# Early activation-table warm-up in the attention setup, and a new step order for the second attention layer

A Trainium2 kernel in raw Bass, reviewed for correctness before it was run.

## The reference

~~~python
import numpy as np
import jax
import jax.numpy as jnp
def _softmax(x, axis=-1):
    return jax.nn.softmax(x, axis=axis)
def _gelu(x):
    return jax.nn.gelu(x, approximate=True)
def _silu(x):
    return jax.nn.silu(x)
def _sigmoid(x):
    return jax.nn.sigmoid(x)
def _layernorm(x, axis=-1, eps=1e-05):
    m = jnp.mean(x, axis=axis, keepdims=True)
    v = jnp.var(x, axis=axis, keepdims=True)
    return (x - m) / jnp.sqrt(v + eps)
def _scatter_add(tgt, idx, src, axis=0):
    return tgt.at[idx].add(src)
def _segment_sum(src, seg, n):
    return jax.ops.segment_sum(src, seg, n)
kernel_name = 'mk_flamingo_gated_d2_seqx_r4_bbfdb1'
def setup_inputs(seed: int=0):
    np.random.seed(seed)
    _w = jnp.asarray
    def _rec_inputs():
        import jax
        import jax.numpy as jnp
        _rk = jax.random.key(seed)
        x = -0.0002928 + 1 * jax.random.normal(jax.random.fold_in(_rk, 1), (16, 256, 256), jnp.float32)
        _lenS = 256 - jax.random.randint(jax.random.fold_in(_rk, 7), (16,), 0, max(1, 256 // 4) + 1, jnp.int32)
        _lenS2 = 77 - jax.random.randint(jax.random.fold_in(_rk, 8), (16,), 0, max(1, 77 // 4) + 1, jnp.int32)
        _ctx_1024P = jax.random.normal(jax.random.fold_in(_rk, 11), (16, 16, 256), jnp.float32)
        _ctx_1024c = jax.random.dirichlet(jax.random.fold_in(_rk, 511), 0.3 * jnp.ones((16,), jnp.float32), (16, 77))
        _ctx_1024t = jnp.einsum('bsk,bkd->bsd', _ctx_1024c, _ctx_1024P)
        _ctx_1024t = _ctx_1024t * jax.lax.rsqrt(jnp.mean(jnp.square(_ctx_1024t)) + 1e-12) * 0.953939
        ctx_1024 = -0.000191848 + 0.999787 * (_ctx_1024t + 0.3 * jax.random.normal(jax.random.fold_in(_rk, 611), (16, 77, 256), jnp.float32))
        _g = jax.random.normal(jax.random.fold_in(_rk, 9001), (2, 2), jnp.float32)
        _g = jnp.sign(_g) * jnp.maximum(jnp.abs(_g), 1.0) + (_g == 0) * 1.0
        g_xattn = _g[0]
        g_ffn = _g[1]
        return (x, ctx_1024, g_xattn, g_ffn)
    x, ctx_1024, g_xattn, g_ffn = _rec_inputs()
    def _L0_xattn_setup():
        import jax, jax.numpy as jnp
        import numpy as np
        D_MODEL = 256
        NUM_HEADS = 16
        DEPTH = D_MODEL // NUM_HEADS
        key = jax.random.key(seed)
        ks = jax.random.split(key, 10)
        B, T, C = (2, 512, 768)
        s = 1.0 / np.sqrt(D_MODEL)
        inp = {'x': jax.random.normal(ks[0], (B, T, D_MODEL), dtype=jnp.float32), 'context': jax.random.normal(ks[1], (B, C, D_MODEL), dtype=jnp.float32), 'Wq': jax.random.normal(ks[2], (D_MODEL, D_MODEL), dtype=jnp.float32) * s, 'bq': jnp.zeros((D_MODEL,), dtype=jnp.float32), 'Wk': jax.random.normal(ks[3], (D_MODEL, D_MODEL), dtype=jnp.float32) * s, 'bk': jnp.zeros((D_MODEL,), dtype=jnp.float32), 'Wv': jax.random.normal(ks[4], (D_MODEL, D_MODEL), dtype=jnp.float32) * s, 'bv': jnp.zeros((D_MODEL,), dtype=jnp.float32), 'Wo': jax.random.normal(ks[5], (D_MODEL, D_MODEL), dtype=jnp.float32) * s, 'bo': jnp.zeros((D_MODEL,), dtype=jnp.float32)}
        return inp
    _L0_xattn_all = _L0_xattn_setup()
    _L0_xattn_in = {k: v for k, v in _L0_xattn_all.items() if k in ('Wq', 'bq', 'Wk', 'bk', 'Wv', 'bv', 'Wo', 'bo')}
    del _L0_xattn_all
    def _L0_ffn_setup():
        import jax, jax.numpy as jnp
        import numpy as np
        BLOCK = 32
        W_BITS = 4
        ACT_BITS = 16
        def act_qdq(x):
            qmax = 2.0 ** (ACT_BITS - 1) - 1.0
            scale = jnp.maximum(jnp.max(jnp.abs(x)) / qmax, 1e-12)
            return jnp.clip(jnp.round(x / scale), -qmax - 1.0, qmax) * scale
        def fixed_qdq_u16(x):
            scale = 1.0 / 65536.0
            return jnp.clip(jnp.round(x / scale), 0.0, 65535.0) * scale
        def lpbq_dequant(w):
            O, I = w.shape
            qmax = 2.0 ** (W_BITS - 1) - 1.0
            wb = w.reshape(O, I // BLOCK, BLOCK)
            s = jnp.maximum(jnp.max(jnp.abs(wb), axis=-1, keepdims=True) / qmax, 1e-12)
            wq = jnp.clip(jnp.round(wb / s), -qmax - 1.0, qmax) * s
            return wq.reshape(O, I)
        key = jax.random.key(seed)
        k1, k2, k3, k4 = jax.random.split(key, 4)
        B, S, H, I = (2, 1024, 256, 768)
        x = jax.random.normal(k1, (B, S, H), jnp.float32)
        w_gate = jax.random.normal(k2, (I, H), jnp.float32) * 0.02
        w_up = jax.random.normal(k3, (I, H), jnp.float32) * 0.02
        w_down = jax.random.normal(k4, (H, I), jnp.float32) * 0.02
        return {'x': x, 'w_gate': w_gate, 'w_up': w_up, 'w_down': w_down}
    _L0_ffn_all = _L0_ffn_setup()
    _L0_ffn_in = {k: v for k, v in _L0_ffn_all.items() if k in ('w_gate', 'w_up', 'w_down')}
    del _L0_ffn_all
    def _L1_xattn_setup():
        import jax, jax.numpy as jnp
        import numpy as np
        B, N, M = (2, 512, 512)
        Q_DIM = 256
        HEADS = 8
        DIM_HEAD = 64
        INNER = HEADS * DIM_HEAD
        key = jax.random.key(seed)
        ks = jax.random.split(key, 7)
        s_in = 1.0 / np.sqrt(Q_DIM)
        s_out = 1.0 / np.sqrt(INNER)
        return {'x': jax.random.normal(ks[0], (B, N, Q_DIM), dtype=jnp.float32), 'context': jax.random.normal(ks[1], (B, M, Q_DIM), dtype=jnp.float32), 'Wq': jax.random.normal(ks[2], (Q_DIM, INNER), dtype=jnp.float32) * s_in, 'Wk': jax.random.normal(ks[3], (Q_DIM, INNER), dtype=jnp.float32) * s_in, 'Wv': jax.random.normal(ks[4], (Q_DIM, INNER), dtype=jnp.float32) * s_in, 'Wo': jax.random.normal(ks[5], (INNER, Q_DIM), dtype=jnp.float32) * s_out, 'bo': jax.random.normal(ks[6], (Q_DIM,), dtype=jnp.float32) * 0.01}
    _L1_xattn_all = _L1_xattn_setup()
    _L1_xattn_in = {k: v for k, v in _L1_xattn_all.items() if k in ('Wq', 'Wk', 'Wv', 'Wo', 'bo')}
    del _L1_xattn_all
    def _L1_ffn_setup():
        import jax, jax.numpy as jnp
        import numpy as np
        D_MODEL = 256
        EXPANSION = 4
        D_HIDDEN = D_MODEL * EXPANSION
        NUM_STAGES = int(np.log2(D_HIDDEN))
        def butterfly(y, weights, dim):
            lead = y.shape[:-1]
            for stage in range(weights.shape[0]):
                s = 2 ** stage
                nb = dim // (2 * s)
                yr = y.reshape(*lead, nb, 2, s)
                a = yr[..., 0, :]
                b = yr[..., 1, :]
                w = weights[stage].reshape(nb, s, 2, 2)
                na = w[..., 0, 0] * a + w[..., 0, 1] * b
                nb2 = w[..., 1, 0] * a + w[..., 1, 1] * b
                y = jnp.stack([na, nb2], axis=-2).reshape(*lead, dim)
            return y
        key = jax.random.key(seed)
        ks = jax.random.split(key, 6)
        B, S = (4, 512)
        x = jax.random.normal(ks[0], (B, S, D_MODEL), jnp.float32)
        W_exp = jax.random.normal(ks[1], (D_MODEL, D_HIDDEN), jnp.float32) * 0.02
        b_exp = jnp.zeros((D_HIDDEN,), jnp.float32)
        up_weights = jax.random.normal(ks[2], (NUM_STAGES, D_HIDDEN // 2, 2, 2), jnp.float32) * 0.02
        up_bias = jnp.zeros((D_HIDDEN,), jnp.float32)
        down_weights = jax.random.normal(ks[3], (NUM_STAGES, D_HIDDEN // 2, 2, 2), jnp.float32) * 0.02
        W_con = jax.random.normal(ks[4], (D_HIDDEN, D_MODEL), jnp.float32) * 0.02
        b_con = jnp.zeros((D_MODEL,), jnp.float32)
        down_bias = jnp.zeros((D_MODEL,), jnp.float32)
        return dict(x=x, W_exp=W_exp, b_exp=b_exp, up_weights=up_weights, up_bias=up_bias, down_weights=down_weights, W_con=W_con, b_con=b_con, down_bias=down_bias)
    _L1_ffn_all = _L1_ffn_setup()
    _L1_ffn_in = {k: v for k, v in _L1_ffn_all.items() if k in ('W_exp', 'b_exp', 'up_weights', 'up_bias', 'down_weights', 'W_con', 'b_con', 'down_bias')}
    del _L1_ffn_all
    return {'x': x, 'ctx_1024': ctx_1024, 'g_xattn': g_xattn, 'g_ffn': g_ffn, 'L0_xattn_Wq': _L0_xattn_in['Wq'], 'L0_xattn_bq': _L0_xattn_in['bq'], 'L0_xattn_Wk': _L0_xattn_in['Wk'], 'L0_xattn_bk': _L0_xattn_in['bk'], 'L0_xattn_Wv': _L0_xattn_in['Wv'], 'L0_xattn_bv': _L0_xattn_in['bv'], 'L0_xattn_Wo': _L0_xattn_in['Wo'], 'L0_xattn_bo': _L0_xattn_in['bo'], 'L0_ffn_w_gate': _L0_ffn_in['w_gate'], 'L0_ffn_w_up': _L0_ffn_in['w_up'], 'L0_ffn_w_down': _L0_ffn_in['w_down'], 'L1_xattn_Wq': _L1_xattn_in['Wq'], 'L1_xattn_Wk': _L1_xattn_in['Wk'], 'L1_xattn_Wv': _L1_xattn_in['Wv'], 'L1_xattn_Wo': _L1_xattn_in['Wo'], 'L1_xattn_bo': _L1_xattn_in['bo'], 'L1_ffn_W_exp': _L1_ffn_in['W_exp'], 'L1_ffn_b_exp': _L1_ffn_in['b_exp'], 'L1_ffn_up_weights': _L1_ffn_in['up_weights'], 'L1_ffn_up_bias': _L1_ffn_in['up_bias'], 'L1_ffn_down_weights': _L1_ffn_in['down_weights'], 'L1_ffn_W_con': _L1_ffn_in['W_con'], 'L1_ffn_b_con': _L1_ffn_in['b_con'], 'L1_ffn_down_bias': _L1_ffn_in['down_bias']}
def reference(x, ctx_1024, g_xattn, g_ffn, L0_xattn_Wq, L0_xattn_bq, L0_xattn_Wk, L0_xattn_bk, L0_xattn_Wv, L0_xattn_bv, L0_xattn_Wo, L0_xattn_bo, L0_ffn_w_gate, L0_ffn_w_up, L0_ffn_w_down, L1_xattn_Wq, L1_xattn_Wk, L1_xattn_Wv, L1_xattn_Wo, L1_xattn_bo, L1_ffn_W_exp, L1_ffn_b_exp, L1_ffn_up_weights, L1_ffn_up_bias, L1_ffn_down_weights, L1_ffn_W_con, L1_ffn_b_con, L1_ffn_down_bias):
    import jax
    import jax.numpy as jnp
    def _L0_xattn_ref(x, context, Wq, bq, Wk, bk, Wv, bv, Wo, bo):
        import jax, jax.numpy as jnp
        import numpy as np
        D_MODEL = 256
        NUM_HEADS = 16
        DEPTH = D_MODEL // NUM_HEADS
        B, T, D = x.shape
        C = context.shape[1]
        H, d = (NUM_HEADS, DEPTH)
        q = x @ Wq.T + bq
        k = context @ Wk.T + bk
        v = context @ Wv.T + bv
        q = q.reshape(B, T, H, d).transpose(0, 2, 1, 3)
        k = k.reshape(B, C, H, d).transpose(0, 2, 1, 3)
        v = v.reshape(B, C, H, d).transpose(0, 2, 1, 3)
        scores = jnp.einsum('bhtd,bhcd->bhtc', q, k) / jnp.sqrt(jnp.asarray(d, x.dtype))
        attn = jax.nn.softmax(scores, axis=-1)
        out = jnp.einsum('bhtc,bhcd->bhtd', attn, v)
        out = out.transpose(0, 2, 1, 3).reshape(B, T, D)
        return out @ Wo.T + bo
    def _L0_ffn_ref(x, w_gate, w_up, w_down):
        import jax, jax.numpy as jnp
        import numpy as np
        BLOCK = 32
        W_BITS = 4
        ACT_BITS = 16
        def act_qdq(x):
            qmax = 2.0 ** (ACT_BITS - 1) - 1.0
            scale = jnp.maximum(jnp.max(jnp.abs(x)) / qmax, 1e-12)
            return jnp.clip(jnp.round(x / scale), -qmax - 1.0, qmax) * scale
        def fixed_qdq_u16(x):
            scale = 1.0 / 65536.0
            return jnp.clip(jnp.round(x / scale), 0.0, 65535.0) * scale
        def lpbq_dequant(w):
            O, I = w.shape
            qmax = 2.0 ** (W_BITS - 1) - 1.0
            wb = w.reshape(O, I // BLOCK, BLOCK)
            s = jnp.maximum(jnp.max(jnp.abs(wb), axis=-1, keepdims=True) / qmax, 1e-12)
            wq = jnp.clip(jnp.round(wb / s), -qmax - 1.0, qmax) * s
            return wq.reshape(O, I)
        x = act_qdq(x)
        up = act_qdq(x @ lpbq_dequant(w_up).T)
        gate = act_qdq(x @ lpbq_dequant(w_gate).T)
        sig = fixed_qdq_u16(jax.nn.sigmoid(gate))
        gate = act_qdq(gate * sig)
        o = act_qdq(gate * up)
        return o @ lpbq_dequant(w_down).T
    def _L1_xattn_ref(x, context, Wq, Wk, Wv, Wo, bo):
        import jax, jax.numpy as jnp
        import numpy as np
        B, N, M = (2, 512, 512)
        Q_DIM = 256
        HEADS = 8
        DIM_HEAD = 64
        INNER = HEADS * DIM_HEAD
        scale = DIM_HEAD ** (-0.5)
        def split_heads(t):
            b, n, _ = t.shape
            return t.reshape(b, n, HEADS, DIM_HEAD).transpose(0, 2, 1, 3)
        q = split_heads(x @ Wq)
        k = split_heads(context @ Wk)
        v = split_heads(context @ Wv)
        sim = jnp.einsum('bhid,bhjd->bhij', q, k) * scale
        attn = jax.nn.softmax(sim, axis=-1)
        out = jnp.einsum('bhij,bhjd->bhid', attn, v)
        out = out.transpose(0, 2, 1, 3).reshape(x.shape[0], x.shape[1], INNER)
        return out @ Wo + bo
    def _L1_ffn_ref(x, W_exp, b_exp, up_weights, up_bias, down_weights, W_con, b_con, down_bias):
        import jax, jax.numpy as jnp
        import numpy as np
        D_MODEL = 256
        EXPANSION = 4
        D_HIDDEN = D_MODEL * EXPANSION
        NUM_STAGES = int(np.log2(D_HIDDEN))
        def butterfly(y, weights, dim):
            lead = y.shape[:-1]
            for stage in range(weights.shape[0]):
                s = 2 ** stage
                nb = dim // (2 * s)
                yr = y.reshape(*lead, nb, 2, s)
                a = yr[..., 0, :]
                b = yr[..., 1, :]
                w = weights[stage].reshape(nb, s, 2, 2)
                na = w[..., 0, 0] * a + w[..., 0, 1] * b
                nb2 = w[..., 1, 0] * a + w[..., 1, 1] * b
                y = jnp.stack([na, nb2], axis=-2).reshape(*lead, dim)
            return y
        h = jnp.einsum('bsd,dh->bsh', x, W_exp) + b_exp
        h = butterfly(h, up_weights, D_HIDDEN)
        h = jax.nn.gelu(h + up_bias, approximate=False)
        h = butterfly(h, down_weights, D_HIDDEN)
        y = jnp.einsum('bsh,hd->bsd', h, W_con) + b_con
        return y + down_bias
    x = x + jnp.tanh(g_xattn[0]) * _L0_xattn_ref(_layernorm(x, axis=-1), ctx_1024, L0_xattn_Wq, L0_xattn_bq, L0_xattn_Wk, L0_xattn_bk, L0_xattn_Wv, L0_xattn_bv, L0_xattn_Wo, L0_xattn_bo)
    x = x + jnp.tanh(g_ffn[0]) * _L0_ffn_ref(_layernorm(x, axis=-1), L0_ffn_w_gate, L0_ffn_w_up, L0_ffn_w_down)
    x = x + jnp.tanh(g_xattn[1]) * _L1_xattn_ref(_layernorm(x, axis=-1), ctx_1024, L1_xattn_Wq, L1_xattn_Wk, L1_xattn_Wv, L1_xattn_Wo, L1_xattn_bo)
    x = x + jnp.tanh(g_ffn[1]) * _L1_ffn_ref(_layernorm(x, axis=-1), L1_ffn_W_exp, L1_ffn_b_exp, L1_ffn_up_weights, L1_ffn_up_bias, L1_ffn_down_weights, L1_ffn_W_con, L1_ffn_b_con, L1_ffn_down_bias)
    return x
_drawn_inputs = setup_inputs
def setup_inputs(seed=0):
    import zlib
    import numpy as np
    out = dict(_drawn_inputs(seed))
    spreads = {'g_ffn': (-1.0, 0.6),
     'L0_xattn_bq': (0.0, 0.511),
     'L0_xattn_bk': (0.0, 0.8),
     'L0_xattn_bv': (0.0, 0.1),
     'L0_xattn_bo': (0.0, 0.1),
     'L1_ffn_b_exp': (0.0, 0.1),
     'L1_ffn_up_bias': (0.0, 0.1),
     'L1_ffn_b_con': (0.0, 0.1),
     'L1_ffn_down_bias': (0.0, 0.1)}
    factors = {'L0_ffn_w_gate': 2.923, 'L0_ffn_w_up': 2.786, 'L0_ffn_w_down': 2.779, 'L1_xattn_bo': 7.066}
    for name, (base, spread) in spreads.items():
        noise = np.random.default_rng([zlib.crc32(name.encode()), seed]).standard_normal(out[name].shape)
        drawn = base * np.exp(spread * noise) if base else spread * noise
        out[name] = jnp.asarray(drawn.astype(out[name].dtype))
    for name, factor in factors.items():
        out[name] = (out[name] * factor).astype(out[name].dtype)
    return out
~~~

## The kernel before

This version passed the check below.

Parts that the change does not touch are left out, as marked.

~~~python
from contextlib import ExitStack
import concourse.bass as bass
from concourse import mybir
F32 = mybir.dt.float32
F32R = mybir.dt.float32r
I16 = mybir.dt.int16
U16 = mybir.dt.uint16
ALU = mybir.AluOpType
ACT = mybir.ActivationFunctionType
AX = mybir.AxisListType
RMAX = bass.bass_isa.ReduceOp.max
P = 128
D = 256
DC = D // P
B = 16
T = 256
TT = T // P
S = 77
NT = B * TT
LN_EPS = 1e-5
BLOCK = 32
ACT_MAX = 32767.0
TINY = 1e-12
GT = 512
# ... lines 25 to 45 left out
    elif k == 2:
        dve.reciprocal(scale[:, 2, :], scale[:, 1, :]).then_inc(step, 1)
    elif k == 3:
        dve.tensor_tensor(cv, flat, per_block(2), ALU.mult).then_inc(step, 1)
    elif k == 4:
        dve.tensor_scalar(code[:], code[:], -8.0, 7.0, ALU.max, ALU.min).then_inc(step, 1)
    else:
        dve.tensor_tensor(flat, cv, per_block(1), ALU.mult).then_inc(done, 1)
def attention(nc, env, layer, heads, inner, wqkv, wo, bq, bk, bv, gbias, gate, ctx_t, x_in):
    d = inner // heads
    C = inner // P
    HPC = P // d
    HP = heads // 2
    NP = C // 2
    NG = TT * heads // 4
    DV = d + 1
    SCALE = float(d) ** -0.5
    first = x_in is not None
    xres, banks, ident = env["xres"], env["banks"], env["ident"]
    T0, T1, X0, X1, S0, S1, O0, O1 = banks
    wide = heads * DV > 512
    mx_banks = [X0] if wide else [X0, X1]
    NMX = len(mx_banks)
    def out_of(t, h):
        if wide and h == heads - 1:
            return X1[:, t * DV:(t + 1) * DV]
        return (O0, O1)[t][:, h * DV:(h + 1) * DV]
    sems = []
    ctx = ExitStack()
    with ctx:
        def sb(name, shape, dt=F32):
            return ctx.enter_context(nc.sbuf_tensor(f"a{layer}_{name}", shape, dt))
        def sem(name):
            sems.append(nc.alloc_semaphore(f"a{layer}_{name}"))
            return sems[-1]
        w_hi = sb("w_hi", [P, DC, 3 * inner], F32R)
        w_lo = sb("w_lo", [P, DC, 3 * inner], F32R)
        wo_hi = sb("wo_hi", [P, C, D], F32R)
        wo_lo = sb("wo_lo", [P, C, D], F32R)
        k_hi = sb("k_hi", [P, C, B * S], F32R)
        k_lo = sb("k_lo", [P, C, B * S], F32R)
        values = sb("values", [P, B, heads, DV])
        bqk = sb("bqk", [P, 2, C])
        bv_all = sb("bv_all", [P, inner])
        gb = sb("gb", [P, D])
        tg = sb("tg", [P, 1])
        minus_half = sb("minus_half", [P, TT])
        eps = sb("eps", [P, TT])
        head_mask = sb("head_mask", [P, HPC])
        pick = sb("pick", [P, heads, S + 1], F32R)
        x_loaded = [sem("x_loaded0"), sem("x_loaded1")]
        def load(sp, b, par):
            sp.dma_start(xres[:, bass.ds(b * TT, TT), :],
                         x_in[bass.ds(b * T, T), :].rearrange("(t p) d -> p t d", p=P)).then_inc(x_loaded[par], 16)
        mv = sb("mv", [P, TT, 2])
        bn = sb("bn", [P, TT, 6])
        var = sb("var", [P, TT])
        rstd = sb("rstd", [P, TT])
        xn = sb("xn", [P, TT, D])
        passed = sem("passed")
        ln_cleared, ln_bn, ln_stats, ln_eps, ln_rstd, ln_xn, biased = (sem(x) for x in (
            "ln_cleared", "ln_bn", "ln_stats", "ln_eps", "ln_rstd", "ln_xn", "biased"))
        def xtile(b, t):
            return xres[:, bass.ds(b * TT + t, 1), :].rearrange("p o d -> p (o d)")
        def ln_moments(dve, b, par):
            if first:
                if isinstance(b, int):
                    dve.wait_ge(x_loaded[par], 16 * (b // 2 + 1))
                else:
                    dve.wait_ge(x_loaded[par], (b - par) * 8 + 16)
                    dve.sem_inc(passed, 1)
            for t in range(TT):
                last = dve.bn_stats(bn[:, t, :], xtile(b, t))
            last.then_inc(ln_bn, 1)
            dve.wait_ge(ln_bn, b + 1)
            dve.sem_inc(passed, 1)
            for t in range(TT):
                last = dve.bn_aggr(mv[:, t, :], bn[:, t, :])
            last.then_inc(ln_stats, 1)
        def ln_inverse(pool, b):
            pool.wait_ge(ln_stats, b + 1)
            pool.tensor_tensor(var[:], mv[:, :, 1], eps[:], ALU.add).then_inc(ln_eps, 1)
            pool.wait_ge(ln_eps, b + 1)
            pool.tensor_tensor(rstd[:], var[:], minus_half[:], ALU.pow).then_inc(ln_rstd, 1)
        def ln_normalise(dve, b):
            dve.wait_ge(ln_rstd, b + 1)
            for t in range(TT):
                last = dve.tensor_scalar(xn[:, t, :], xtile(b, t), mv[:, t, 0:1], rstd[:, t:t + 1],
                                         ALU.subtract, ALU.mult)
            last.then_inc(ln_xn, 1)
        def add_bias(pool, b):
            pool.wait_ge(ln_xn, b + 1)
            for t in range(TT):
# ... lines 139 to 141 left out
        with setup:
            def tmp(name, shape, dt=F32):
                return setup.enter_context(nc.sbuf_tensor(f"a{layer}_{name}", shape, dt))
# ... lines 145 to 158 left out
            KN = [(0, 412), (412, 410), (822, 410)]
            KJ = [(i, c, n0, n) for i, (n0, n) in enumerate(KN) for c in range(C)]
            k_banks = [T0, T1, X0, X1, O0, O1]
            NKB = len(k_banks)
            W_PARTS = [slice(inner, 2 * inner), slice(2 * inner, 3 * inner), slice(0, inner)]
            N_SMALL = 4 + (3 if first else 0)
# ... lines 165 to 172 left out
                            sp.dma_start(c_raw[:, :, n0:n0 + nn],
                                         ctx_t[:, n0:n0 + nn].rearrange("(c p) n -> p c n", p=P)).then_inc(c_in[i], 16)
                        if first:
                            load(sp, 0, 0)
                sp.dma_start(wo_raw[:], wo.rearrange("(c p) n -> p c n", p=P)).then_inc(o_in, 16)
                sp.dma_start(bo_raw[:], gbias).then_inc(small_in, 16)
                sp.dma_start(gate_raw[:], gate).then_inc(small_in, 16)
                sp.dma_start(head_mask[:], env[f"mask{layer}"]).then_inc(small_in, 16)
                sp.dma_start(pick_raw[:], env[f"pick{layer}"]).then_inc(small_in, 16)
                if first:
                    sp.dma_start(bqk[:, 0, :], bq).then_inc(small_in, 16)
                    sp.dma_start(bqk[:, 1, :], bk).then_inc(small_in, 16)
                    sp.dma_start(bv_all[:], bv).then_inc(small_in, 16)
                    load(sp, 1, 1)
            @block.gpsimd
            def _(pool):
                pool.memset(minus_half[:], -0.5).then_inc(ln_cleared, 1)
                pool.memset(eps[:], LN_EPS).then_inc(ln_cleared, 1)
                pool.wait_ge(ln_cleared, 2)
                if not first:
                    ln_inverse(pool, 0)
                pool.memset(values[:], 0.0).then_inc(v_cleared, 1)
                pool.wait_ge(v_cleared, 1)
                pool.memset(values[:, :, :, d:DV], 1.0).then_inc(v_cleared, 1)
                if first:
                    ln_inverse(pool, 0)
            @block.scalar
            def _(act):
                for n, cols in enumerate(W_PARTS):
                    act.wait_ge(w_in[n], 16)
                    act.activation(w_hi[:, :, cols], w_raw[:, :, cols], ACT.Copy).then_inc(w_rounded, 1)
                    if n == 0:
                        for i, (n0, nn) in enumerate(KN):
                            act.wait_ge(c_in[i], 16)
                            act.activation(c_hi[:, :, n0:n0 + nn], c_raw[:, :, n0:n0 + nn],
                                           ACT.Copy).then_inc(c_rounded, 1)
                act.wait_ge(o_in, 16)
                act.activation(wo_hi[:], wo_raw[:], ACT.Copy).then_inc(o_rounded, 1)
                act.wait_ge(small_in, 16 * N_SMALL)
                act.activation(tg[:], gate_raw[:], ACT.Tanh).then_inc(g_done, 1)
                act.activation(pick[:], pick_raw[:], ACT.Copy)
                for n, (_, c, n0, nn) in enumerate(KJ):
                    act.wait_ge(k_sum, n + 1)
                    bias = bqk[:, 1, c:c + 1] if first else 0.0
                    act.activation(k_hi[:, c, n0:n0 + nn], k_banks[n % NKB][:, 0:nn], ACT.Identity,
                                   bias=bias).then_inc(k_rounded, 1)
            @block.vector
            def _(dve):
                if not first:
                    ln_moments(dve, 0, 0)
                    ln_normalise(dve, 0)
                for n, cols in enumerate(W_PARTS):
                    if first and n == 1:
                        ln_moments(dve, 0, 0)
                    if first and n == 2:
                        ln_normalise(dve, 0)
                    dve.wait_ge(w_rounded, n + 1)
                    dve.tensor_tensor(w_lo[:, :, cols], w_raw[:, :, cols], w_hi[:, :, cols].bitcast(F32),
                                      ALU.subtract).then_inc(w_split, 1)
                    if n == 0:
                        for i, (n0, nn) in enumerate(KN):
                            dve.wait_ge(c_rounded, i + 1)
                            dve.tensor_tensor(c_lo[:, :, n0:n0 + nn], c_raw[:, :, n0:n0 + nn],
                                              c_hi[:, :, n0:n0 + nn].bitcast(F32), ALU.subtract).then_inc(c_split, 1)
                dve.wait_ge(o_rounded, 1)
                dve.tensor_tensor(wo_lo[:], wo_raw[:], wo_hi[:].bitcast(F32), ALU.subtract)
                dve.wait_ge(g_done, 1)
                dve.tensor_scalar(gb[:], bo_raw[:], tg[:, 0:1], None, ALU.mult)
                for n, (_, c, n0, nn) in enumerate(KJ):
                    dve.wait_ge(k_rounded, n + 1)
                    bias = bqk[:, 1, c:c + 1] if first else 0.0
                    dve.scalar_tensor_tensor(
                        out=k_lo[:, c, n0:n0 + nn], in0=k_banks[n % NKB][:, 0:nn], scalar=bias,
                        in1=k_hi[:, c, n0:n0 + nn].bitcast(F32), op0=ALU.add, op1=ALU.subtract,
                    ).then_inc(k_done, 1)
                dve.wait_ge(v_cleared, 2)
                for b in range(B):
                    dve.wait_ge(v_sum, b + 1)
                    src = (S0, S1)[b % 2][0:S, 0:inner].rearrange("p (h v) -> p h v", h=heads)
                    dst = values[0:S, b, :, 0:d]
                    if first:
                        dve.tensor_tensor(dst, src, bv_all[0:S, :].rearrange("p (h v) -> p h v", h=heads),
                                          ALU.add).then_inc(v_done, 1)
                    else:
                        dve.tensor_copy(dst, src).then_inc(v_done, 1)
            @block.tensor
            def _(pe):
                pe.wait_ge(w_split, 1)
                for n, (i, c, n0, nn) in enumerate(KJ):
                    pe.wait_ge(c_split, i + 1)
                    if n >= NKB:
                        pe.wait_ge(k_done, n + 1 - NKB)
                    for kc in range(DC):
# ... lines 266 to 275 left out
                        last = three_passes(nc, (S0, S1)[b % 2][0:S, 0:inner],
                                            c_hi[:, kc, b * S:(b + 1) * S], c_lo[:, kc, b * S:(b + 1) * S],
                                            w_hi[:, kc, 2 * inner:3 * inner], w_lo[:, kc, 2 * inner:3 * inner],
                                            kc == 0, kc == DC - 1)
                    last.then_inc(v_sum, 1)
        xt_hi = sb("xt_hi", [P, DC, T], F32R)
        xt_lo = sb("xt_lo", [P, DC, T], F32R)
        q_hi = sb("q_hi", [P, 2, C, T], F32R)
        q_lo = sb("q_lo", [P, 2, C, T], F32R)
        kb_hi = sb("kb_hi", [P, 2, C, HPC, S], F32R)
        kb_lo = sb("kb_lo", [P, 2, C, HPC, S], F32R)
        maxima = sb("maxima", [P, TT, heads])
        mt = sb("mt", [P, 2, T], F32R)
        prob = sb("prob", [P, 2, 2, T])
        rden = sb("rden", [P, TT, heads])
        att = sb("att", [P, TT, inner])
        at_hi = sb("at_hi", [P, C, T], F32R)
        at_lo = sb("at_lo", [P, C, T], F32R)
        mv2 = sb("mv2", [P, TT, 2])
        bn2 = sb("bn2", [P, TT, 6])
        var2 = sb("var2", [P, TT])
        xn2 = sb("xn2", [P, TT, D])
        if first:
            ffn = env["ffn_weights"]
            FW = ffn["quantised"].shape[2]
            FW_PIECES = B - 4
            fw = sb("fw", [P, 3 * FW])
            fw_code = sb("fw_code", [P, 3 * FW // FW_PIECES], I16)
            fw_scale = sb("fw_scale", [P, 3, 3 * FW // FW_PIECES // BLOCK])
            fw_in, fw_step, fw_done, fw_sent = sem("fw_in"), sem("fw_step"), sem("fw_done"), sem("fw_sent")
        cleared = sem("cleared")
        xt_ready, xt_rounded, xt_split = sem("xt_ready"), sem("xt_rounded"), sem("xt_split")
        q_ready, q_rounded, q_split = sem("q_ready"), sem("q_rounded"), sem("q_split")
        kb_ready, kb_lo_ready = sem("kb_ready"), sem("kb_lo_ready")
        mx_scores, mx_taken, mt_ready, mt_copied = (sem(x) for x in (
            "mx_scores", "mx_taken", "mt_ready", "mt_copied"))
        scores, probs, outs = sem("scores"), sem("probs"), sem("outs")
        den_ready, att_ready = sem("den_ready"), sem("att_ready")
        at_ready, at_rounded, at_split = sem("at_ready"), sem("at_rounded"), sem("at_split")
        proj_ready, x_updated = sem("proj_ready"), sem("x_updated")
        n_bn, n_stats, n_eps, n_rstd, n_xn, n_max = (sem(x) for x in (
            "n_bn", "n_stats", "n_eps", "n_rstd", "n_xn", "n_max"))
        if HP == 8:
            SLOT = ("s0 xt w0 kb w1 s1 p0 q0 w2 s2 p1 w3 at0 w4 s3 p2 mx0 mx1 w5 pr0 pr1 st1 s4 p3 mx2 mx3 ln s5 p4 "
                    "mx4 mx5 xn s6 p5 mx6 mx7 st2 s7 p6 mt p7 norm").split()
        else:
            SLOT = ("s0 xt kb s1 p0 q0 at0 q1 s2 p1 at1 mx0 s3 mx1 p2 mx2 p3 mx3 ln pr0 norm mt xn pr1").split()
        FRONT = {"kb", "xt", "mt"} | {f"q{n}" for n in range(NP)} | {f"mx{n}" for n in range(NG)}
        BACK = {"pr0", "pr1", "st1", "st2"} | {f"at{n}" for n in range(NP)}
        def slots(eng, step):
            def slot(b, par, pre=True, front=True, middle=True, back=True):
                for what in SLOT:
                    if what[0] == "w":
                        if not isinstance(b, int):
                            step(what, b, par)
                        continue
                    if what in ("ln", "xn"):
                        if pre:
                            step(what, b + 2, par)
                    elif what in FRONT:
                        if front:
                            step(what, b + 1, 1 - par)
                    elif what in BACK:
                        if back:
                            step(what, b - 1, 1 - par)
                    elif middle:
                        step(what, b, par)
            slot(-1, 1, middle=False, back=False)
            slot(0, 0, back=False)
            with eng.Fori(0, (B - 4) // 2) as j:
                slot(j * 2 + 1, 1)
                slot(j * 2 + 2, 0)
            slot(B - 3, 1)
            slot(B - 2, 0, pre=False)
            slot(B - 1, 1, pre=False, front=False)
            slot(B, 0, pre=False, front=False, middle=False)
        def masked_keys(eng, full, masked, b, par):
            for c in range(C):
                src = full[:, c, bass.ds(b * S, S)].bitcast(F32)
                last = eng.tensor_tensor(masked[:, par, c, :, :], src.unsqueeze(1).to_broadcast([P, HPC, S]),
                                         head_mask[:].unsqueeze(2).to_broadcast([P, HPC, S]), ALU.mult)
            return last
        block = ctx.enter_context(nc.Block())
        @block.sync
        def _(sp):
            if first:
                for par in range(2):
                    sp.wait_ge(x_loaded[par], 16)
                    load(sp, 2 + par, par)
                for n, w in enumerate(("w_gate", "w_up")):
                    sp.dma_start(fw[:, n * FW:(n + 1) * FW].rearrange("p (f d) -> p f d", d=D),
                                 ffn[w].rearrange("(f p) d -> p f d", p=P)).then_inc(fw_in, 16)
                sp.dma_start(fw[:, 2 * FW:3 * FW].rearrange("p (o f) -> p o f", o=DC),
# ... lines 369 to 378 left out
        def _(pool):
            pool.memset(mt[:].bitcast(F32), 0.0).then_inc(cleared, 1)
            pool.memset(prob[:], 0.0).then_inc(cleared, 1)
            def step(what, b, par):
                if what == "kb":
                    if not (isinstance(b, int) and b < 2):
                        pool.wait_ge(outs, (b - 1) * HP)
                    masked_keys(pool, k_lo, kb_lo, b, par).then_inc(kb_lo_ready, 1)
                elif what == "ln":
                    ln_inverse(pool, b)
                    add_bias(pool, b)
# ... lines 390 to 398 left out
        def _(act):
            act.wait_ge(cleared, 2)
            def step(what, b, par):
                if what == "xt":
                    act.wait_ge(xt_ready, b + 1)
                    act.activation(xt_hi[:], T0[:, :], ACT.Copy).then_inc(xt_rounded, 1)
                elif what[0] == "q":
# ... lines 406 to 412 left out
                    last.then_inc(q_rounded, 1)
                elif what == "mt":
                    act.wait_ge(mt_ready, b + 1)
                    act.activation(mt[0:heads, par, :], T0[0:heads, 0:T], ACT.Copy).then_inc(mt_copied, 1)
                elif what[0] == "s" and what[1] != "t":
                    n = int(what[1])
# ... lines 419 to 430 left out
        def _(dve):
            dve.sem_inc(x_updated, 1)
            def step(what, b, par):
                if what == "norm":
                    dve.wait_ge(outs, (b + 1) * HP)
                    for t in range(TT):
# ... lines 437 to 453 left out
                    last.then_inc(att_ready, 1)
                elif what == "ln":
                    ln_moments(dve, b, par)
                elif what == "xn":
                    ln_normalise(dve, b)
                elif what == "kb":
                    masked_keys(dve, k_hi, kb_hi, b, par).then_inc(kb_ready, 1)
                elif what[0] == "w":
                    dve.wait_ge(fw_in, 48)
                    quantise_weights(dve, fw, fw_code, fw_scale, b - 1, int(what[1]), fw_step, fw_done)
                elif what == "xt":
                    dve.wait_ge(xt_rounded, b + 1)
                    dve.tensor_tensor(xt_lo[:].rearrange("p a b -> p (a b)"), T0[:, :],
# ... lines 467 to 485 left out
                elif what[:2] == "at":
                    n = int(what[2])
                    dve.wait_ge(at_rounded, b * NP + n + 1)
                    dve.tensor_tensor(at_lo[:, 2 * n:2 * n + 2, :].rearrange("p a b -> p (a b)"), T1[:, :],
                                      at_hi[:, 2 * n:2 * n + 2, :].rearrange("p a b -> p (a b)").bitcast(F32),
                                      ALU.subtract).then_inc(at_split, 1)
                elif what == "pr1":
                    dve.wait_ge(proj_ready, b + 1)
                    dve.wait_ge(biased, b + 1)
                    for t in range(TT):
                        x = xtile(b, t)
                        last = dve.scalar_tensor_tensor(out=x, in0=T1[:, t * D:(t + 1) * D], scalar=tg[:, 0:1],
                                                        in1=x, op0=ALU.mult, op1=ALU.add)
                    last.then_inc(x_updated, 1)
# ... lines 500 to 524 left out
        def _(pe):
            def step(what, b, par):
                if what == "xt":
                    pe.wait_ge(ln_xn, b + 1)
                    pe.wait_ge(mt_copied, b)
                    for c in range(DC):
                        for t in range(TT):
                            last = pe.transpose(T0[:, c * T + t * P:c * T + (t + 1) * P],
                                                xn[:, t, c * P:(c + 1) * P], ident[:])
                    last.then_inc(xt_ready, 1)
                elif what[0] == "q":
# ... lines 536 to 544 left out
                elif what[:2] == "mx":
# ... lines 546 to 559 left out
                    last.then_inc(mx_scores, 1)
                elif what == "mt":
                    pe.wait_ge(mx_taken, (b + 1) * NG)
                    for t in range(TT):
                        last = pe.transpose(T0[0:heads, t * P:(t + 1) * P], maxima[:, t, :], ident[:])
                    last.then_inc(mt_ready, 1)
                elif what[0] == "s" and what[1] != "t":
# ... lines 567 to 572 left out
                    for hh in range(2):
# ... lines 574 to 576 left out
                        three_passes(nc, out, kb_hi[:, par, c, r, :], kb_lo[:, par, c, r, :],
                                     q_hi[:, par, c, :], q_lo[:, par, c, :], True, False)
                        last = pe.matmul(out, pick[:, h, 0:S], mt[:, par, :], start=False, stop=True)
                    last.then_inc(scores, 1)
                elif what[0] == "p" and what[1] != "r":
# ... lines 582 to 617 left out
def quantised_ffn(nc, env, weights, gate, butterfly):
# ... lines 619 to 621 left out
    FT = HID0 // P
    G = NT * P // GT
    GTT = GT // P
    sems = []
    ctx = ExitStack()
    with ctx:
        def sb(name, shape, dt=F32):
            return ctx.enter_context(nc.sbuf_tensor(f"f0_{name}", shape, dt))
        def sem(name):
            sems.append(nc.alloc_semaphore(f"f0_{name}"))
# ... lines 632 to 635 left out
        unit = sb("unit", [P, 5])
        tg = sb("tg", [P, 1])
        warm = sb("warm", [P, 1])
        amax = sb("amax", [P, 2, G, FT])
        SX, SG, SU, S2, SO = range(5)
# ... lines 641 to 643 left out
        HT = HID1 // P
        TOP = HT.bit_length() - 1
        LOW = P.bit_length() - 1
# ... lines 647 to 649 left out
        w_hi = wide.enter_context(nc.sbuf_tensor("f0_w_hi", [P, 2, DC, HID0], F32R))
        w_lo = wide.enter_context(nc.sbuf_tensor("f0_w_lo", [P, 2, DC, HID0], F32R))
# ... lines 652 to 675 left out
        with ExitStack() as setup:
            wval = setup.enter_context(nc.sbuf_tensor("f0_wval", [P, 3 * FT, D], F32))
# ... lines 678 to 691 left out
            def _(sp):
                for n in range(3):
                    sp.dma_start(wval[:, n * FT:(n + 1) * FT, :].rearrange("p f d -> p (f d)"),
                                 weights[:, n, :]).then_inc(w_in[n], 16)
                sp.dma_start(tg[:], gate).then_inc(g_in, 16)
            @block.vector
            def _(dve):
# ... lines 699 to 721 left out
            def _(act):
# ... lines 723 to 725 left out
                act.wait_ge(g_in, 16)
                act.activation(tg[:], tg[:], ACT.Tanh)
        with wide, ExitStack() as ph:
            def tmp(name, shape, dt=F32):
                return ph.enter_context(nc.sbuf_tensor(f"f0_{name}", shape, dt))
            xn = tmp("xn", [P, GTT, D])
            xcode = tmp("xcode", [P, GTT, D], I16)
            xt_hi = tmp("xt_hi", [P, 2, DC, GT], F32R)
            xt_lo = tmp("xt_lo", [P, 2, DC, GT], F32R)
            NU = 3
# ... lines 736 to 741 left out
            M = 2 * FT
            HW = D // 2
# ... lines 744 to 748 left out
            def slots(eng, step):
                def slot(g, par, front=True, back=True):
                    for n in range(M):
                        if front and n == 1:
                            step("ln", 0, g + 1, 1 - par)
                        if front and n == 5:
                            step("x", 0, g + 1, 1 - par)
# ... lines 756 to 764 left out
            def _(dve):
                def step(what, n, g, par):
                    if what == "ln":
                        for t in range(GTT):
                            last = dve.tensor_scalar(
                                xn[:, t, :], xres[:, bass.ds(g * GTT + t, 1), :].rearrange("p o d -> p (o d)"),
                                env["mean_all"][:, bass.ds(g * GTT + t, 1)],
                                env["rstd_all"][:, bass.ds(g * GTT + t, 1)], ALU.subtract, ALU.mult)
                        last.then_inc(x_normed, 1)
                        dve.wait_ge(x_normed, g + 1)
                        dve.tensor_scalar(xcode[:], xn[:], codes[:, SX:SX + 1], None, ALU.mult).then_inc(x_coded, 1)
                        dve.wait_ge(x_coded, g + 1)
                        dve.tensor_copy(xn[:], xcode[:]).then_inc(x_float, 1)
                    elif what == "x":
                        for c in range(DC):
# ... lines 780 to 788 left out
            def _(pe):
                def step(what, n, g, par):
                    if what == "x":
                        pe.wait_ge(x_float, g + 1)
                        for c in range(DC):
                            pe.wait_ge(xt_split, g * DC)
                            for t in range(GTT):
                                last = pe.transpose((T0, T1)[c][:, t * P:(t + 1) * P],
                                                    xn[:, t, c * P:(c + 1) * P], ident[:])
                            last.then_inc(xt_ready, 1)
                    elif what == "m":
# ... lines 800 to 853 left out
        NCH = 12
        CW = FT * NT * P // NCH
# ... lines 856 to 859 left out
        NR = 3
        u_back = [sem(f"u_back{n}") for n in range(NR)]
        first_u = sb("first_u", [P, CW])
        with ExitStack() as ph:
            b_own = ph.enter_context(nc.sbuf_tensor("f0_b_own", [P, 2, HT, P], F32))
            b_cross = ph.enter_context(nc.sbuf_tensor("f0_b_cross", [P, 2, HT, P], F32))
            flip = ph.enter_context(nc.sbuf_tensor("f0_flip", [P, 2, P], F32))
# ... lines 867 to 882 left out
            gcode = ph.enter_context(nc.sbuf_tensor("f0_gcode", [P, 2, CW], I16))
            sig = ph.enter_context(nc.sbuf_tensor("f0_sig", [P, 2, CW], F32))
            scode = ph.enter_context(nc.sbuf_tensor("f0_scode", [P, 2, CW], U16))
# ... lines 886 to 958 left out
            def _(act):
                act.activation(warm[:], tg[:], ACT.Sigmoid)
                act.wait_ge(t_scale, 4)
                def chunk(i, par, again):
# ... lines 963 to 985 left out
        with ExitStack() as ph:
            ubuf = [first_u] + [ph.enter_context(nc.sbuf_tensor(f"f0_uback{n}", [P, CW], F32)) for n in range(1, NR)]
            ucode = ph.enter_context(nc.sbuf_tensor("f0_ucode", [P, 2, CW], I16))
            gcode = ph.enter_context(nc.sbuf_tensor("f0_g2code", [P, 2, CW], I16))
            d_max, d_all, d_scale = sem("d_max"), sem("d_all"), sem("d_scale")
            ucoded, g2coded, multiplied, d_maxed = (sem(x) for x in ("ucoded", "g2coded", "multiplied", "d_maxed"))
            y = ph.enter_context(nc.sbuf_tensor("f0_y", [P, HT, D + 1], F32))
            z = ph.enter_context(nc.sbuf_tensor("f0_z2", [P, HT * (D + 1)], F32))
            z_tiles = z[:, 0:HT * D].rearrange("p (t d) -> p t d", d=D)
            y_own = z[:].rearrange("p (t d) -> p t d", d=D + 1)
            HWB = D // 2 + 1
# ... lines 997 to 1105 left out
        with ExitStack() as ph:
            ocode = ph.enter_context(nc.sbuf_tensor("f0_ocode", [P, 2, FT, T], I16))
            o_hi = ph.enter_context(nc.sbuf_tensor("f0_o_hi", [P, 2, FT, T], F32R))
            o_lo = ph.enter_context(nc.sbuf_tensor("f0_o_lo", [P, 2, FT, T], F32R))
            back = ph.enter_context(nc.sbuf_tensor("f0_back", [P, 1], F32))
# ... lines 1111 to 1120 left out
            def _(dve):
                dve.tensor_reduce(small[:, 1:2], cmax[:, 0:NCH], AX.X, ALU.max).then_inc(e_max, 1)
                dve.wait_ge(e_all, 1)
                scale_steps(dve, SO, e_scale, 0)
                dve.tensor_tensor(back[:], scales[:, SO:SO + 1], tg[:, 0:1], ALU.mult).then_inc(e_scale, 1)
                dve.wait_ge(e_scale, 5)
                def code(b, par, again):
                    if again:
                        dve.wait_ge(o_split, b - 1)
                    dve.tensor_scalar(ocode[:, par, :, :], hid[:, :, bass.ds(b * T, T)], codes[:, SO:SO + 1], None,
                                      ALU.mult).then_inc(ocoded, 1)
                def split(b, par):
                    dve.wait_ge(o_rounded, b + 1)
                    dve.tensor_tensor(o_lo[:, par, :, :], ocode[:, par, :, :], o_hi[:, par, :, :].bitcast(F32),
# ... lines 1135 to 1143 left out
                code(1, 1, False)
                split(0, 0)
                code(2, 0, True)
                split(1, 1)
                code(3, 1, True)
                with dve.Fori(0, B // 2 - 2) as j:
                    add(j * 2, 0)
                    split(j * 2 + 2, 0)
                    code(j * 2 + 4, 0, True)
                    add(j * 2 + 1, 1)
                    split(j * 2 + 3, 1)
                    code(j * 2 + 5, 1, True)
                for b in range(B - 4, B):
                    add(b, b % 2)
                    if b < B - 2:
                        split(b + 2, b % 2)
            @block.scalar
            def _(act):
# ... lines 1162 to 1190 left out
def butterfly_ffn(nc, env, w1_dram, w2_dram, up_bias, out_bias, gate, out):
    xres, banks, ident = env["xres"], env["banks"], env["ident"]
    T0, T1, X0, X1, S0, S1, O0, O1 = banks
    HT = HID1 // P
    G = NT * P // GT
    GTT = GT // P
    sems = []
    ctx = ExitStack()
    with ctx:
        def sb(name, shape, dt=F32):
            return ctx.enter_context(nc.sbuf_tensor(f"f1_{name}", shape, dt))
        def sem(name):
            sems.append(nc.alloc_semaphore(f"f1_{name}"))
# ... lines 1204 to 1209 left out
        gb = sb("gb", [P, D])
        tg = sb("tg", [P, 1])
        minus_half = sb("minus_half", [P, GTT])
        eps = sb("eps", [P, GTT])
# ... lines 1214 to 1220 left out
        TURNS = [(c, t0) for c in range(DC) for t0 in range(0, HT, 4)]
# ... lines 1222 to 1225 left out
        rstd = sb("rstd", [P, GTT])
        xn = sb("xn", [P, GTT, D])
        xt_hi = sb("xt_hi", [P, 2, DC, GT], F32R)
        xt_lo = sb("xt_lo", [P, 2, DC, GT], F32R)
# ... lines 1230 to 1241 left out
        def slots(eng, step):
            def slot(g, par, front=True, middle=True, back=True):
                for m in range(HT):
                    if isinstance(g, int) and g == -1 and m == 0:
                        step("w2", 0, 0, 0)
                    if front and m == 1:
                        step("ln", 0, g + 2, par)
                        if isinstance(g, int) and g == -2:
                            step("weights", 0, 0, 0)
# ... lines 1251 to 1268 left out
        def _(dve):
            def xtile(g, t):
                return xres[:, bass.ds(g * GTT + t, 1), :].rearrange("p o d -> p (o d)")
            def step(what, n, g, par):
                if what == "ln":
                    for t in range(GTT):
                        last = dve.bn_stats(bn[:, t, :], xtile(g, t))
# ... lines 1276 to 1282 left out
                    for t in range(GTT):
                        last = dve.tensor_scalar(xn[:, t, :], xtile(g, t), mv[:, t, 0:1], rstd[:, t:t + 1],
                                                 ALU.subtract, ALU.mult)
                    last.then_inc(ln_xn, 1)
# ... lines 1287 to 1294 left out
                elif what == "w2":
                    dve.tensor_tensor(gb[:], ob[:, 0, :], ob[:, 1, :], ALU.add).then_inc(ob_sum, 1)
                    dve.wait_ge(g_done, 1)
                    dve.wait_ge(ob_sum, 1)
                    dve.tensor_scalar(gb[:], gb[:], tg[:, 0:1], None, ALU.mult).then_inc(gb_ready, 1)
                    dve.wait_ge(v_rounded, 1)
                    dve.tensor_tensor(w2_lo[:], v[:], w2_hi[:].bitcast(F32), ALU.subtract).then_inc(w2_ready, 1)
# ... lines 1302 to 1312 left out
                elif what == "y":
                    dve.wait_ge(y_sum, g * GTT + n + 1)
                    dve.wait_ge(biased, g + 1)
                    x = xtile(g, n)
                    dve.scalar_tensor_tensor(out=x, in0=ybank[n % 2][:, 0:D], scalar=tg[:, 0:1], in1=x,
                                             op0=ALU.mult, op1=ALU.add).then_inc(y_added, 1)
            slots(dve, step)
# ... lines 1320 to 1336 left out
        def _(act):
            def step(what, n, g, par):
# ... lines 1339 to 1347 left out
                elif what == "w2":
                    act.wait_ge(small_in, 48)
                    act.activation(tg[:], tg[:], ACT.Tanh).then_inc(g_done, 1)
                    act.wait_ge(v_in, 16)
                    act.activation(w2_hi[:], v[:], ACT.Copy).then_inc(v_rounded, 1)
# ... lines 1353 to 1362 left out
        def _(pe):
            def step(what, n, g, par):
# ... lines 1365 to 1371 left out
                elif what == "x":
                    pe.wait_ge(ln_xn, g + 1)
                    pe.wait_ge(xt_split, g * DC)
                    for c in range(DC):
                        for t in range(GTT):
                            last = pe.transpose((T0, T1)[c][:, t * P:(t + 1) * P], xn[:, t, c * P:(c + 1) * P],
                                                ident[:])
                        last.then_inc(xt_ready, 1)
# ... lines 1380 to 1405 left out
        def _(sp):
            sp.dma_start(u[:], w1_dram).then_inc(u_in, 16)
            sp.dma_start(ub[:], up_bias).then_inc(small_in, 16)
            sp.dma_start(ob[:], out_bias).then_inc(small_in, 16)
            sp.dma_start(tg[:], gate).then_inc(small_in, 16)
            sp.dma_start(v[:], w2_dram).then_inc(v_in, 16)
            with sp.Fori(0, G) as g:
# ... lines 1413 to 1416 left out
def build(nc, a, out):
    with ExitStack() as ctx:
        env = {"banks": [ctx.enter_context(nc.psum_tensor(f"bank{n}", [P, 512], F32)) for n in range(8)],
               "u_dram": nc.dram_tensor("u_spill", (P, HID0 // P, NT * P), F32, kind="Internal").ap()}
        env["ffn_weights"] = {name: a[name] for name in ("w_gate", "w_up", "w_down")}
        env["ffn_weights"]["quantised"] = nc.dram_tensor("w_quantised", (P, 3, HID0 * D // P), F32,
                                                         kind="Internal").ap()
        butterfly = {name: a[name] for name in ("top_coef", "low_coef", "flips", "w_con", "w_exp_t")}
        butterfly["w1_dram"] = nc.dram_tensor("w1_spill", (P, HID1 // P, D + 1), F32, kind="Internal").ap()
        butterfly["w2_dram"] = nc.dram_tensor("w2_spill", (P, HID1 // P, D), F32, kind="Internal").ap()
        for name, shape in (("xres", [P, NT, D]), ("ident", [P, P]), ("mean_all", [P, NT]),
                            ("rstd_all", [P, NT]), ("amax_x", [P, B])):
            env[name] = ctx.enter_context(nc.sbuf_tensor(name, shape, F32))
        for layer in range(2):
            env[f"mask{layer}"], env[f"pick{layer}"] = a[f"mask{layer}"], a[f"pick{layer}"]
        ident_in = ctx.enter_context(nc.semaphore("ident_in"))
# ... lines 1433 to 1444 left out
def kernel(**inputs):
# ... lines 1446 to 1462 left out
    LOW = P.bit_length() - 1
# ... lines 1464 to 1503 left out
    for name, x in arrays.items():
        feed[f"in_{name}"] = np.ascontiguousarray(x)
        args[name] = nc.dram_tensor(f"in_{name}", x.shape, mybir.dt.from_np(x.dtype), kind="ExternalInput").ap()
    out = nc.dram_tensor("out_x", (NT * P, D), F32, kind="ExternalOutput").ap()
# ... lines 1508 to 1511 left out
~~~

## The change

The change trims ScalarE and TensorE idle time around attention. A one-column Exp activation at the end of the setup's ScalarE stream pulls in the exponential's table before the first softmax needs it, writing to a scratch column `warm`. In the eight-head layer's slot order, `s1` moves up beside `s0` so two score groups are queued at the start of each batch. `mx0` also moves ahead of `at1`, so the next batch's maxima start sooner.

~~~diff
--- before.py
+++ after.py
@@ -88,8 +88,9 @@
         bqk = sb("bqk", [P, 2, C])
         bv_all = sb("bv_all", [P, inner])
         gb = sb("gb", [P, D])
         tg = sb("tg", [P, 1])
+        warm = sb("warm", [P, 1])
         minus_half = sb("minus_half", [P, TT])
         eps = sb("eps", [P, TT])
         head_mask = sb("head_mask", [P, HPC])
         pick = sb("pick", [P, heads, S + 1], F32R)
@@ -215,8 +216,9 @@
                     act.wait_ge(k_sum, n + 1)
                     bias = bqk[:, 1, c:c + 1] if first else 0.0
                     act.activation(k_hi[:, c, n0:n0 + nn], k_banks[n % NKB][:, 0:nn], ACT.Identity,
                                    bias=bias).then_inc(k_rounded, 1)
+                act.activation(warm[:], tg[:], ACT.Exp)
             @block.vector
             def _(dve):
                 if not first:
                     ln_moments(dve, 0, 0)
@@ -318,9 +320,9 @@
         if HP == 8:
             SLOT = ("s0 xt w0 kb w1 s1 p0 q0 w2 s2 p1 w3 at0 w4 s3 p2 mx0 mx1 w5 pr0 pr1 st1 s4 p3 mx2 mx3 ln s5 p4 "
                     "mx4 mx5 xn s6 p5 mx6 mx7 st2 s7 p6 mt p7 norm").split()
         else:
-            SLOT = ("s0 xt kb s1 p0 q0 at0 q1 s2 p1 at1 mx0 s3 mx1 p2 mx2 p3 mx3 ln pr0 norm mt xn pr1").split()
+            SLOT = ("s0 s1 xt kb p0 q0 at0 q1 s2 p1 mx0 at1 s3 mx1 p2 mx2 p3 mx3 ln pr0 norm mt xn pr1").split()
         FRONT = {"kb", "xt", "mt"} | {f"q{n}" for n in range(NP)} | {f"mx{n}" for n in range(NG)}
         BACK = {"pr0", "pr1", "st1", "st2"} | {f"at{n}" for n in range(NP)}
         def slots(eng, step):
             def slot(b, par, pre=True, front=True, middle=True, back=True):
~~~

## The check

The check is the build for the chip, then a run in the instruction-level simulator with its race detector on. The run must end, and the outputs must be finite and agree with the reference within bounds. The ways it can end:

A. it passes
B. a data race: two accesses to the same memory (SBUF, PSUM or DRAM) that nothing orders, a PSUM bank conflict among them
C. a semaphore race: a wait that different increments can meet, or an increment or clear that is not ordered with a wait and can change what the wait sees
D. deadlock or hang: instructions wait on each other for ever, whether the build finds the cycle, the simulator stops, or the run times out
E. NaN or inf turns up in an output or on the way
F. wrong values: finite, but they differ from the reference by more than the check allows
G. a read of memory that was never written or still holds another tile's data, or an access out of bounds
H. the build refuses the kernel: no space, an operand or instruction that the hardware rules do not allow, or a check of the builder such as low-precision accumulation
I. the chip stops the program with an error

## The review, before the run

**The new Exp reads `tg`, which ScalarE wrote in the same block.** The writer is `act.activation(tg[:], gate_raw[:], ACT.Tanh).then_inc(g_done, 1)`. The new reader is `act.activation(warm[:], tg[:], ACT.Exp)`. ScalarE never waits on `g_done`; only VectorE does. The question is whether a wait in between gives the order transitively.

Between the two, ScalarE waits only on `k_sum`, from TensorE. TensorE waits on `w_split`, `c_split` and, `if n >= NKB`, on `k_done`. `w_split` 1 and `c_split` 1 to 3 are all raised before VectorE's `dve.wait_ge(g_done, 1)`, so they carry nothing about `tg`. `k_done` comes after that wait, so it would.

- Layer 1: inner = 512, C = 4, so `KJ` has 12 entries and `NKB` = 6. The entry n = 6 waits `k_done` >= 1, and ScalarE then waits `k_sum` >= 7. The Tanh is therefore ordered before the Exp.
- Layer 0: inner = 256, C = 2, so `KJ` has 6 entries. `n >= NKB` is never true, and TensorE never waits on `k_done` in the key loop. No semaphore path leads from the Tanh to the Exp; only program order on one engine does.

The rest of the file does not rely on program order for a read after a write. `bn_stats` to `bn_aggr` goes through `dve.wait_ge(ln_bn, b + 1)`. Pool waits `ln_cleared` 2 on its own memsets. The weight quantiser raises `step` between its stages although other VectorE instructions sit between most of them. The existing FFN warm-up reads a `tg` written in an earlier block.

The Trainium skill's page on VectorE perf modes says engine order does not make such a read safe without a semaphore, though one intervening op removed it on silicon. Here one `pick` copy and six `k_hi` activations intervene, so the value would probably be right. A detector that follows semaphores would still report the pair.

**Slot order, layer 1 (HP = 4, NP = 2, NG = 4).** Every engine walks the same `SLOT` list, so a deadlock needs a step that waits on a later one.
- `s1` early: bank S1 and the second half of `prob` were last used by `s3`/`p3` of the previous slot, which still precede it. `kb`, `q` and `mt` for this batch come from the previous slot. Safe, as far as the visible lines show.
- `xt` after `s1`: it waits `ln_xn` and `mt_copied`, both met in earlier slots. T0 is not a score bank.
- `kb` after `s1`: it writes the other parity. Pool's `pool.wait_ge(outs, (b - 1) * HP)` covers the last readers.
- `mx0` before `at1`: `wide` is true (8 × 65 = 520), so `mx` uses X0 alone, while `at1` uses T1. `q0` and `q1` still precede it. `maxima` was last read by the previous slot's `mt`.
- `at1` before `pr0`: still so, and `at_split` still follows `at0`.
- Counts: each name appears once, as before, so no semaphore total moves.

**Other checks.**
- Space: `warm` adds four bytes per partition. Layer 1 comes to roughly 195 KiB against about 208 KiB usable.
- Names: `a0_warm` and `a1_warm` do not clash with `f0_warm`.
- Numerics: exp of a tanh is finite, and nothing reads `warm`.
- Setup end: the next block starts after this one ends, so the `warm` write is not in flight with later work.

**Least trusted place:** the unsynchronised `tg` read in layer 0. The omitted lines of the `s`, `p` and `mx` steps are second.

A 32%, B 57%, C 2%, D 4%, E 1%, F 2%, G 1%, H 1%, I 0%.

Forecast: B.

## The result

The version failed with a data race.

~~~text
RaceCondition: Single-core race (core 0)
READ(a0_tg) without proper synchronization with prior op WRITE(a0_tg) which is Activation instruction #8, but this READ is only synchronized with Activation instructions through #4.
Prior Instruction I-114 : ACT Activation wait:S[a0_small_in]>=112 out=[dt.float32@a0_tg_set:[[1, 128], [1, 1]]] in=[dt.float32@a0_gate_raw_set:[[1, 128], [1, 1]], 0, 1, 0] func=ActivationFunctionType.Tanh  update:S[a0_g_done]++1
Current Instruction I-128 : ACT Activation out=[dt.float32@a0_warm_set:[[1, 128], [1, 1]]] in=[dt.float32@a0_tg_set:[[1, 128], [1, 1]], 0, 1, 0] func=ActivationFunctionType.Exp 
~~~

## The repair

A later version passed the same check. Against the failing version:

~~~diff
--- before.py
+++ after.py
@@ -211,19 +211,19 @@
                 act.activation(wo_hi[:], wo_raw[:], ACT.Copy).then_inc(o_rounded, 1)
                 act.wait_ge(small_in, 16 * N_SMALL)
                 act.activation(tg[:], gate_raw[:], ACT.Tanh).then_inc(g_done, 1)
                 act.activation(pick[:], pick_raw[:], ACT.Copy)
                 for n, (_, c, n0, nn) in enumerate(KJ):
                     act.wait_ge(k_sum, n + 1)
                     bias = bqk[:, 1, c:c + 1] if first else 0.0
                     act.activation(k_hi[:, c, n0:n0 + nn], k_banks[n % NKB][:, 0:nn], ACT.Identity,
                                    bias=bias).then_inc(k_rounded, 1)
-                act.activation(warm[:], tg[:], ACT.Exp)
+                act.activation(warm[:], gate_raw[:], ACT.Exp)
             @block.vector
             def _(dve):
                 if not first:
                     ln_moments(dve, 0, 0)
                     ln_normalise(dve, 0)
                 for n, cols in enumerate(W_PARTS):
                     if first and n == 1:
                         ln_moments(dve, 0, 0)
                     if first and n == 2:
~~~

## Why

The fault is the new line `act.activation(warm[:], tg[:], ACT.Exp)` in the ScalarE stream of the attention setup. It reads `tg`, which the same stream writes with `act.activation(tg[:], gate_raw[:], ACT.Tanh).then_inc(g_done, 1)`. Only VectorE waits on `g_done`. ScalarE itself has no wait on it, and program order on one engine does not order a read after a write for the detector.

The numbers in the message can be counted from layer 0's ScalarE code:

- `w_hi` for the first entry of `W_PARTS` is Activation 1.
- The three `c_hi` pieces of `KN` are 2, 3 and 4.
- The other two `w_hi` parts are 5 and 6, and `wo_hi` is 7.
- The Tanh is 8, which is the message's "Activation instruction #8".
- `pick` is 9, the six `k_hi` activations are 10 to 15, and the Exp is 16.

The phrase "through #4" comes from the wait chain. Before the Exp, ScalarE waits on `k_sum`, which TensorE raises. In the key loop TensorE waits for `w_split` 1 and for `c_split` up to 3.

VectorE raises `c_split` 3 after `dve.wait_ge(c_rounded, i + 1)` with i = 2. That increment of `c_rounded` comes from the third `c_hi`, Activation 4. Nothing in the chain knows of a later ScalarE instruction.

`k_done` would carry that knowledge, because VectorE raises it after `dve.wait_ge(g_done, 1)`. In the key loop TensorE waits on it only `if n >= NKB`. In layer 0, C = 2 gives six entries in `KJ`, and `NKB` is 6, so that wait is never issued.

In layer 1, C = 4 gives twelve entries. The entry n = 6 waits `k_done` 1, and ScalarE then waits `k_sum` 7, which orders Tanh before Exp. By that count layer 1 has no race. The run stopped in layer 0, so this was not run separately.

The repair changes one operand: `act.activation(warm[:], gate_raw[:], ACT.Exp)`. `gate_raw` is filled by a DMA that counts into `small_in`, and ScalarE has already passed `act.wait_ge(small_in, 16 * N_SMALL)`. With `N_SMALL` = 7 that is 112, the value in the tool text, and it needs the full 16 from every one of the seven loads.

The Tanh only reads `gate_raw`, so two ScalarE reads of it do not conflict. The unordered pair is gone, so this is a cure and not a silencing. The Exp's result matters to nobody, so changing its input changes no value that is used.

The repair touches nothing else. The `warm` allocation and the new `SLOT` order for the second layer stay as they were and passed the check, so they are not at fault.

A wait on `g_done` before the original Exp should also order the pair (not run).

## On a chip

Harm on a chip is unlikely: seven ScalarE instructions stand between the Tanh and the Exp, and `warm`, new in this change, has no reader, so even a stale `tg` could not reach the output. The Trainium skill's page on VectorE perf modes does report stale same-engine reads without a semaphore on trn2, a ScalarE accumulator output among them, but says that in the VectorE measurements one intervening op removed the effect. No chip run of this kernel is shown.

## The review in hindsight

The review named both the cause and the letter. The deciding step was to ask whether any wait between the Tanh and the Exp gives the order at second hand, and to follow `k_sum` back through TensorE's waits for each layer. The count "C = 2, so `KJ` has 6 entries. `n >= NKB` is never true" separates layer 0 from layer 1, and the tool's `a0_tg` agrees with it.

Its statement that `w_split` 1 and `c_split` 1 to 3 come before the wait on `g_done` fits the tool's "through #4". It also looked at how the rest of the file treats same-engine reads after writes, which gave reason to expect that the detector would object although six `k_hi` activations and the `pick` copy intervene.

Its clearing of the slot order holds too: the repaired version keeps that order and passes.

## What to carry to other kernels

When an instruction is added that reads a buffer written earlier in the same block on the same engine, look for a wait on that engine that leads back to the write, or an explicit drain between the two; distance in program order does not satisfy the race detector. Follow the chain for every configuration, since a conditional wait such as `if n >= NKB` can give the order in one layer and be absent in another. For a table warm-up, whose value is discarded, check that the input it reads is covered by a wait, an explicit drain or a block's end that the engine has already passed.
